# A change to a kernel

A Trainium2 kernel in raw Bass. Each change is traced through the code before it is run; then its result is given, and at the end why.

## The inputs

From the reference program:

~~~python
kernel_name = 'mk_conv_preact_d2_conv_nchw512_r4_e65bf3'
~~~

The reference program's inputs, by name, type and shape:

~~~text
x: float32 [32, 128, 56, 56]
L0_conv_w_offset: float32 [3, 1, 3]
L0_conv_w_deform: float32 [1, 1, 3]
L0_conv_b_deform: float32 [1]
L1_conv_k1_w: float32 [64, 128]
L1_conv_k1_b: float32 [64]
L1_conv_k1_g: float32 [64]
L1_conv_k1_be: float32 [64]
L1_conv_k1_m: float32 [64]
L1_conv_k1_v: float32 [64]
L1_conv_k2_w: float32 [64, 64]
L1_conv_k2_b: float32 [64]
L1_conv_k2_g: float32 [64]
L1_conv_k2_be: float32 [64]
L1_conv_k2_m: float32 [64]
L1_conv_k2_v: float32 [64]
L1_conv_q1_w: float32 [64, 128]
L1_conv_q1_b: float32 [64]
L1_conv_q1_g: float32 [64]
L1_conv_q1_be: float32 [64]
L1_conv_q1_m: float32 [64]
L1_conv_q1_v: float32 [64]
L1_conv_q2_w: float32 [64, 64]
L1_conv_q2_b: float32 [64]
L1_conv_q2_g: float32 [64]
L1_conv_q2_be: float32 [64]
L1_conv_q2_m: float32 [64]
L1_conv_q2_v: float32 [64]
L1_conv_v_w: float32 [64, 128]
L1_conv_v_b: float32 [64]
L1_conv_w_w: float32 [128, 64]
L1_conv_w_b: float32 [128]
~~~

## The kernel

This version passes the check below. Parts that the changes do not touch are left out, as marked.

~~~python
from contextlib import ExitStack
import concourse.bass as bass
from concourse import mybir
F32 = mybir.dt.float32
F32R = mybir.dt.float32r
I32 = mybir.dt.int32
ALU = mybir.AluOpType
ACT = mybir.ActivationFunctionType
P = 128
NIMG = 32
ROUND = 4
ROUNDS = (NIMG - 4) // ROUND
H = W = 56
HALO = 4
HD = 64
GN = 4
EPS = 1e-5
NEG = -1e30
LN3 = 1.0986122886681098
TAPS = 3
UNITS = 7
STRIPS = 7
SIDE = 8
UPIX = SIDE * SIDE
SPIX = UNITS * UPIX
CHUNKS = 8
BLOCKS = 8
PROWS = H + 2 * HALO
BPIX = PROWS * SIDE
PAIRS = 4
KEYS = 4 * UPIX
TILES = 25
BATCH = 448
RAWPIX = PROWS * W
RAWS = 4
RING = 5
EPAIRS = (TILES + 1) // 2
ESTRIPS = 4
BTYPES = 5
SCALE, TRANSPOSE, CONTEXT, FINAL = 1, 3, 5, 6
G_SLOT = [-11, -6, -4, 1, 3, 7, 10]
V_SLOT = [-8, -7, -4, -1, 3, 6, 10, 13]
CH = dict(stats=5, aggr=10, c1=11, d1=12, c2=14, d3=15, p3=15, c3=19, d4=20, a4=21, p4=21, d6=24,
          a6=24, d7=25, p7=25, c4=26, d9=27, p9=28, c5=29, d11=30, p11=30, pw=32, c6=33, d13=34,
          pb=36)
CHAIN_READS = ((2, "d1"), (4, "d3"), (7, "d4"), (11, "d9"), (13, "d11"), (16, "d13"))
STATS_PER_SLOT = 2
N_DG, N_PG, N_CG, N_AG = 16, 33 + 4 + 9, 6, 4
def half_tile(h):
    return divmod(h, UNITS)
def last_tile(s):
    return (UNITS * s + UNITS - 1) // 2
# ... lines 53 to 55 left out
    def __init__(self, offset, register=None):
        self.offset, self.register = offset, register
    def __add__(self, n):
        return Image(self.offset + n, self.register)
    def exists(self):
        return self.register is not None or 0 <= self.offset < NIMG
    def parity(self):
        return self.offset % 2
    def index(self):
        return self.offset if self.register is None else self.register * ROUND + self.offset
class Event:
    def __init__(self, sem, per, step=1):
        self.sem, self.per, self.step = sem, per, step
        self.before, self.here = 0, 0
    def next(self, n=1):
        self.here += n
        return self.sem
    def count(self, m, k):
        return max(0, m.offset // self.step * self.per + k - self.before)
    def end_part(self, rounds):
        self.before += self.here * rounds
        self.here = 0
def lagged(n, t, lag):
    return (n, t - lag) if t >= lag else (n + -1, t - lag + TILES)
def slots(first, last, drain=0, register=None):
# ... lines 81 to 85 left out
def build(nc, x, par, w1, w2, wv, wo, bo, bv, wg, out):
    with ExitStack() as ctx:
        def sb(name, shape, dt=F32):
            return ctx.enter_context(nc.sbuf_tensor(name, shape, dt))
        def sem(name):
            return ctx.enter_context(nc.semaphore(name))
        ident = sb("ident", [P, P])
        ones = sb("ones", [P, P])
        group_avg = sb("group_avg", [P, P])
        band = sb("band", [P, TAPS, P])
        conv = sb("conv", [P, TAPS, P])
        iota_i = sb("iota_i", [P, P], I32)
        iota_f = sb("iota_f", [P, P])
        base_i = sb("base_i", [P, TAPS], I32)
        base_f = sb("base_f", [P, TAPS])
        mhalf = sb("mhalf", [P, 2])
        mask = sb("mask", [P, 2, 2, SIDE, SIDE])
        edge = sb("edge", [P, 2, 2, SIDE, SIDE])
        inside = sb("inside", [P, 3, 3])
        edge_in = sb("edge_in", [P, 2, 2])
        par_s = sb("par_s", [P, 2, 5])
        bn_s = sb("bn_s", [P, 2])
        bn_t = sb("bn_t", [P, 2])
        bn_w = sb("bn_w", [P, 4, 2])
        w1_s = sb("w1_s", [P, P])
        w2_s = sb("w2_s", [P, P])
        wv_s = sb("wv_s", [P, P])
        wo_s = sb("wo_s", [P, P])
        bo_s = sb("bo_s", [P, 1])
        bv_s = sb("bv_s", [P, 1])
        wg_s = sb("wg_s", [P, 13])
        nbd = sb("nbd", [P, 1])
        w1T = sb("w1T", [P, P])
        w2T = sb("w2T", [P, P])
        woT = sb("woT", [P, P])
        wvoT = sb("wvoT", [P, P])
        bv_row = sb("bv_row", [P, P])
        wobv = sb("wobv", [P, P])
        raw = sb("raw", [P, RAWS, RAWPIX])
        xb = sb("xb", [P, PAIRS, CHUNKS, 2, UPIX])
# ... lines 126 to 135 left out
        qq = sb("qq", [P, TILES, P])
        kk = sb("kk", [P, BLOCKS, BPIX])
# ... lines 138 to 141 left out
        zs = sb("zs", [P, RING])
        rz = sb("rz", [P, RING])
        eT = sb("eT", [P, ESTRIPS * UNITS * 2 * UPIX])
        stats = sb("stats", [P, UNITS, 6])
# ... lines 146 to 149 left out
        diag = sb("diag", [P, P])
        pooled_row = sb("pooled_row", [P, P])
        junk = sb("junk", [P, P])
        ps_s = [ctx.enter_context(nc.psum_tensor(f"ps_s{i}", [P, 512], F32)) for i in range(2)]
        ps_t = [ctx.enter_context(nc.psum_tensor(f"ps_t{i}", [P, 512], F32)) for i in range(2)]
        ps_o = [ctx.enter_context(nc.psum_tensor(f"ps_o{i}", [P, 512], F32)) for i in range(2)]
        ps_p = ctx.enter_context(nc.psum_tensor("ps_p", [P, 512], F32))
        ps_v = ctx.enter_context(nc.psum_tensor("ps_v", [P, 512], F32))
# ... lines 158 to 160 left out
        in_par, in_w = sem("in_par"), sem("in_w")
        g_const = sem("g_const")
        g_bn = sem("g_bn")
        g_mask = sem("g_mask")
        v_zero = sem("v_zero")
        v_w = sem("v_w")
        t_w = sem("t_w")
        t_vo = sem("t_vo")
        v_tab = sem("v_tab")
        v_edge = sem("v_edge")
        copied = sem("copied")
        N_ID = 2
        N_BAND = N_ID + 1 + 3 + 4
        with nc.Block() as block:
            @block.sync
            def _(sp):
                sp.dma_start(par_s[:], par.rearrange("p (a b) -> p a b", a=2)).then_inc(in_par, 16)
                sp.dma_start(wg_s[:], wg.partition_broadcast(P)).then_inc(in_par, 16)
                sp.wait_ge(v_zero, 1)
                for s, d in ((w1_s[:], w1), (w2_s[0:HD, 0:HD], w2[0:HD, :]), (w2_s[HD:P, HD:P], w2[HD:P, :]), (wv_s[:], wv), (wo_s[:], wo), (bo_s[:], bo), (bv_s[:], bv)):
                    sp.dma_start(s, d).then_inc(in_w, 16)
                sp.wait_ge(g_mask, 1)
                sp.dma_start(mask[HD:P].rearrange("p a b c d -> p (a b c d)"),
                             mask[0:HD].rearrange("p a b c d -> p (a b c d)")).then_inc(copied, 16)
                sp.wait_ge(copied, 16)
            @block.gpsimd
            def _(gp):
                n = [0]
                def done(instruction):
                    n[0] += 1
                    instruction.then_inc(g_const, 1)
                    gp.wait_ge(g_const, n[0])
                done(gp.memset(ident[:], 0.0))
                done(gp.affine_select(out=ident[:], in_=ident[:], compare_op=ALU.not_equal, fill=1.0,
                                      base=0, pattern=[[-1, P]], channel_multiplier=1))
                done(gp.memset(ones[:], 1.0))
                g3 = group_avg[:].rearrange("p (a b) -> p a b", b=GN)
                done(gp.memset(group_avg[:], 1.0 / GN))
                done(gp.affine_select(out=g3, in_=g3, compare_op=ALU.is_ge, fill=0.0, base=0,
                                      pattern=[[-GN, P // GN], [0, GN]], channel_multiplier=1))
                done(gp.affine_select(out=g3, in_=g3, compare_op=ALU.is_ge, fill=0.0, base=GN - 1,
                                      pattern=[[GN, P // GN], [0, GN]], channel_multiplier=-1))
                done(gp.memset(band[:], 0.0))
                for j in range(TAPS):
                    done(gp.affine_select(out=band[:, j, :], in_=band[:, j, :], compare_op=ALU.not_equal,
                                          fill=1.0, base=1 - j, pattern=[[-1, P]], channel_multiplier=1))
                assert n[0] == N_BAND
                gp.wait_ge(in_par, 32)
                k = [0]
                def bn(instruction):
                    k[0] += 1
                    instruction.then_inc(g_bn, 1)
                    gp.wait_ge(g_bn, k[0])
                bn(gp.memset(mhalf[:], -0.5))
                bn(gp.tensor_scalar(bn_w[:, 0, :], par_s[:, :, 4], EPS, None, ALU.add))
                bn(gp.tensor_tensor(bn_w[:, 1, :], bn_w[:, 0, :], mhalf[:], ALU.pow))
                bn(gp.tensor_tensor(bn_w[:, 2, :], bn_w[:, 1, :], bn_w[:, 1, :], ALU.mult))
                bn(gp.tensor_tensor(bn_w[:, 2, :], bn_w[:, 2, :], bn_w[:, 0, :], ALU.mult))
                bn(gp.tensor_scalar(bn_w[:, 2, :], bn_w[:, 2, :], -0.5, 1.5, ALU.mult, ALU.add))
                bn(gp.tensor_tensor(bn_w[:, 1, :], bn_w[:, 1, :], bn_w[:, 2, :], ALU.mult))
                bn(gp.tensor_tensor(bn_s[:], bn_w[:, 1, :], par_s[:, :, 1], ALU.mult))
                bn(gp.tensor_tensor(bn_w[:, 3, :], par_s[:, :, 0], par_s[:, :, 3], ALU.subtract))
                bn(gp.tensor_tensor(bn_w[:, 3, :], bn_w[:, 3, :], bn_s[:], ALU.mult))
                bn(gp.tensor_tensor(bn_t[:], bn_w[:, 3, :], par_s[:, :, 2], ALU.add))
                bn(gp.tensor_scalar(nbd[:], wg_s[:, 12:13], -1.0, None, ALU.mult))
                done(gp.iota(iota_i[:], pattern=[[1, P]], base=0, channel_multiplier=0))
                done(gp.tensor_copy(iota_f[:], iota_i[:]))
                done(gp.iota(base_i[:], pattern=[[1, TAPS]], base=-1, channel_multiplier=1))
                done(gp.tensor_copy(base_f[:], base_i[:]))
                done(gp.memset(mask[:], NEG))
                taps = {(i * d, j * d) for d in (1, 2, 4) for i in (-1, 0, 1) for j in (-1, 0, 1)}
                for dr, dc in sorted(taps):
                    for half in range(2):
                        first = max(0, HALO + dc - SIDE * half)
                        last = min(SIDE, HALO + dc + SIDE - SIDE * half)
                        if first >= last:
                            continue
                        for i in range(2):
                            m = mask[0:HD, i, half, :, first:last]
                            done(gp.affine_select(out=m, in_=m, compare_op=ALU.not_equal,
                                                  fill=LN3 if dr == dc == 0 else 0.0,
                                                  base=SIDE * (HALO + dr - SIDE * i) - (SIDE * half + first - HALO - dc),
                                                  pattern=[[-SIDE, SIDE], [-1, last - first]],
                                                  channel_multiplier=1))
                gp.memset(zs[:], 1.0).then_inc(g_mask, 1)
            @block.vector
            def _(dve):
                nc.vector.memset(w2_s[:], 0.0).then_inc(v_zero, 1)
                nc.vector.memset(raw[:], 0.0)
                nc.vector.memset(xb[:], 0.0)
                nc.vector.memset(kk[:], 0.0)
                nc.vector.memset(qq[:], 0.0)
                nc.vector.memset(edge[:, 0], 0.0)
                nc.vector.memset(edge[:, 1], 1.0)
                nc.vector.memset(inside[:], 1.0).then_inc(v_edge, 1)
                dve.wait_ge(g_const, N_ID)
                dve.wait_ge(v_edge, 1)
                flat = junk[:].rearrange("p (h r c) -> p h r c", h=2, r=SIDE)
                eye = ident[:].rearrange("p (h r c) -> p h r c", h=2, r=SIDE)
                n = 1
                for k, (hs, rs, cs) in enumerate(((slice(0, 1), slice(0, SIDE), slice(0, HALO)),
                                                  (slice(1, 2), slice(0, SIDE), slice(HALO, SIDE)),
                                                  (slice(0, 2), slice(0, HALO), slice(0, SIDE)),
                                                  (slice(0, 2), slice(HALO, SIDE), slice(0, SIDE)))):
                    nc.vector.memset(junk[:], 1.0).then_inc(v_edge, 1)
                    dve.wait_ge(v_edge, n + 1)
                    nc.vector.memset(flat[:, hs, rs, cs], 0.0).then_inc(v_edge, 1)
                    dve.wait_ge(v_edge, n + 2)
                    nc.vector.scalar_tensor_tensor(diag[:], junk[:], 1.0, ident[:], ALU.mult, ALU.mult,
                                                   accum_out=edge_in[:, k // 2, k % 2:k % 2 + 1]).then_inc(v_edge, 1)
                    dve.wait_ge(v_edge, n + 3)
                    n += 3
                for r in range(3):
                    for c in range(3):
                        row = edge_in[:, 1, r // 2:r // 2 + 1]
                        column = edge_in[:, 0, c // 2:c // 2 + 1]
                        if r != 1 and c != 1:
                            nc.vector.tensor_tensor(inside[:, c, r:r + 1], row, column, ALU.mult).then_inc(v_edge, 1)
                            n += 1
                        elif r != 1 or c != 1:
                            nc.vector.tensor_copy(inside[:, c, r:r + 1], row if r != 1 else column).then_inc(v_edge, 1)
                            n += 1
                dve.wait_ge(v_edge, n)
                dve.wait_ge(g_bn, 12)
                dve.wait_ge(in_w, 7 * 16)
                nc.vector.tensor_scalar(w1_s[:], w1_s[:], bn_s[:, 0:1], None, ALU.mult).then_inc(v_w, 1)
                nc.vector.tensor_scalar(w2_s[:], w2_s[:], bn_s[:, 1:2], None, ALU.mult).then_inc(v_w, 1)
                dve.wait_ge(g_const, N_BAND)
                nc.vector.tensor_scalar(bv_row[:], ones[:], bv_s[:, 0:1], None, ALU.mult).then_inc(v_w, 1)
                for k in range(TAPS):
                    nc.vector.tensor_scalar(conv[:, k, :], band[:, 0, :], wg_s[:, 3 * k:3 * k + 1], None,
                                            ALU.mult).then_inc(v_w, 1)
                for j in (1, 2):
                    dve.wait_ge(v_w, 3 + 3 * j)
                    for k in range(TAPS):
                        nc.vector.scalar_tensor_tensor(conv[:, k, :], band[:, j, :],
                                                       wg_s[:, 3 * k + j:3 * k + j + 1], conv[:, k, :],
                                                       ALU.mult, ALU.add).then_inc(v_w, 1)
                dve.wait_ge(t_w, 1)
                nc.vector.tensor_copy(w1T[:], ps_p[:, 0:P]).then_inc(v_tab, 1)
                nc.vector.tensor_copy(w2T[:], ps_p[:, P:2 * P]).then_inc(v_tab, 1)
                nc.vector.tensor_copy(woT[:], ps_p[:, 2 * P:3 * P]).then_inc(v_tab, 1)
                dve.wait_ge(t_vo, 1)
                nc.vector.tensor_copy(wvoT[:], ps_v[:, 0:P]).then_inc(v_tab, 1)
                nc.vector.tensor_copy(wobv[:], ps_v[:, P:2 * P]).then_inc(v_tab, 1)
                dve.wait_ge(v_tab, 5)
            @block.tensor
            def _(pe):
                pe.wait_ge(g_const, N_ID)
                pe.wait_ge(v_w, 3)
                nc.tensor.transpose(ps_p[:, 0:P], w1_s[:], ident[:])
                nc.tensor.transpose(ps_p[:, P:2 * P], w2_s[:], ident[:])
                nc.tensor.transpose(ps_p[:, 2 * P:3 * P], wo_s[:], ident[:]).then_inc(t_w, 1)
                pe.wait_ge(v_tab, 3)
                nc.tensor.matmul(ps_v[:, 0:P], wv_s[0:HD, :], woT[0:HD, :], start=True, stop=True)
                nc.tensor.matmul(ps_v[:, P:2 * P], bv_row[0:HD, :], woT[0:HD, :], start=True,
                                 stop=True).then_inc(t_vo, 1)
        events = []
# ... lines 319 to 321 left out
        x_in = [event("x_in0", 16, 2), event("x_in1", 16, 2)]
# ... lines 323 to 342 left out
        bs_done = event("bs_done", UNITS)
        dg, pg, cg, ag = event("dg", N_DG), event("pg", N_PG), event("cg", N_CG), event("ag", N_AG)
        K_COPIES = [1, 1, 3, 1, 3, 1, 3]
# ... lines 346 to 351 left out
        def chain_at(n, t):
            for m, rel in ((n + 2, t), (n + 1, t + TILES)):
# ... lines 354 to 357 left out
        X_A, X_B, Y_A, Y_B = 24, 28, 32, 36
        def col(c, n=1):
            return g1[:, c:c + n]
        def images(first, last, drain=0, register=None):
            with nc.Block() as block:
                @block.sync
                def _(sp):
                    def load(m):
                        sp.wait_ge(stored[m.parity()].sem, stored[m.parity()].count(m + -4, 16))
                        sp.wait_ge(x_in[m.parity()].sem, x_in[m.parity()].count(m + -2, 16))
                        sp.dma_start(raw[:, m.offset % RAWS, HALO * W:(HALO + H) * W],
                                     x[m.index(), :, :]).then_inc(x_in[m.parity()].next(16), 16)
# ... lines 370 to 392 left out
                    def slot(n, t):
                        if t == 0 and (n + 2).exists():
                            load(n + 2)
                        m, k = lagged(n, t, FINAL)
# ... lines 397 to 410 left out
                def _(pe):
# ... lines 412 to 490 left out
                    def chain(m, at):
# ... lines 492 to 498 left out
                        def avg(k, src, ready, to):
                            pe.wait_ge(dg.sem, dg.count(m, ready))
                            nc.tensor.matmul(ps_v[:, to:to + 1], group_avg[:], src, start=True,
                                             stop=True).then_inc(cg.next(), 1)
                        if at == CH["c1"]:
                            avg(1, st[:, 0:1], 1, 0)
# ... lines 505 to 516 left out
                        if at == CH["c6"]:
# ... lines 518 to 520 left out
                            nc.tensor.matmul(ps_v[:, 2 * P:3 * P], ones[:], xb_diag[:], start=True,
                                             stop=True).then_inc(cg.next(), 1)
                    def slot(n, t):
                        if n.exists():
# ... lines 525 to 544 left out
                def _(act):
                    def exponentials(n, t):
# ... lines 547 to 605 left out
                def _(gp):
                    def chain(m, at):
                        def steps(first, *instructions):
                            for i, make in enumerate(instructions):
                                gp.wait_ge(pg.sem, pg.count(m, first + i))
# ... lines 611 to 691 left out
                    def slot(n, t):
                        for m, at in chain_at(n, t):
                            chain(m, at)
                        for m, rel in items_at(n, t):
                            for b in range(BLOCKS):
                                if rel == V_SLOT[b // 2 * 2] - 4 + b % 2:
                                    spread(m, b)
# ... lines 699 to 701 left out
                def _(dve):
                    def masked(n, t):
# ... lines 704 to 727 left out
                    def keys(m, g):
                        dve.wait_ge(qk_ps.sem, qk_ps.count(m, g + 1))
# ... lines 730 to 747 left out
                    def chain(m, at):
                        def step(k, instruction):
                            instruction.then_inc(dg.next(), 1)
                            dve.wait_ge(dg.sem, dg.count(m, k))
                        i = (at - CH["stats"]) * STATS_PER_SLOT
                        if i == 0:
                            dve.wait_ge(x_in[m.parity()].sem, x_in[m.parity()].count(m, 16))
                            dve.wait_ge(dg.sem, dg.count(m + -1, 1))
                        if 0 <= i < UNITS:
                            for u in range(i, min(i + STATS_PER_SLOT, UNITS)):
                                first = HALO * W + BATCH * u
                                nc.vector.bn_stats(stats[:, u, :], raw[:, m.offset % RAWS, first:first + BATCH]
                                                   ).then_inc(bs_done.next(), 1)
# ... lines 761 to 802 left out
                    def slot(n, t):
                        m, k = lagged(n, t, SCALE)
# ... lines 805 to 825 left out
        def restart(rounds=1):
            for ev in events:
                ev.end_part(rounds)
            with nc.Block() as block:
                @block.gpsimd
                def _(gp):
                    gp.sem_clear(range(events[0].sem.num, events[-1].sem.num + 1))
        images(-2, 1)
        restart()
        with nc.Fori(0, ROUNDS) as i:
            images(2, 1 + ROUND, register=i)
            restart(ROUNDS)
        images(NIMG - 2, NIMG - 1, drain=FINAL + 1)
def kernel(**inputs):
# ... lines 840 to 861 left out
    args = [nc.dram_tensor(k, t.shape, _mybir.dt.from_np(t.dtype), kind="ExternalInput").ap()
            for k, t in arrays.items()]
    args.append(nc.dram_tensor("out_0_dram", (NIMG, P, H * W), _mybir.dt.float32, kind="ExternalOutput").ap())
# ... lines 865 to 868 left out
~~~

## The check

Each version is built for the chip and then run in the instruction-level simulator with its race detector on. The run must end, and the outputs must be finite and agree with the reference within bounds. A version can fail by a data race, a semaphore race, a deadlock, NaN or inf, wrong values, a read of memory that it has not written, or a refusal by the build. The simulator fills memory that was never written with NaN and refuses most reads of bytes that still belong to an earlier tile.

## Change 1, to the kernel above

~~~diff
--- before.py
+++ after.py
@@ -40,11 +40,12 @@
 SCALE, TRANSPOSE, CONTEXT, FINAL = 1, 3, 5, 6
 G_SLOT = [-11, -6, -4, 1, 3, 7, 10]
 V_SLOT = [-8, -7, -4, -1, 3, 6, 10, 13]
-CH = dict(stats=5, aggr=10, c1=11, d1=12, c2=14, d3=15, p3=15, c3=19, d4=20, a4=21, p4=21, d6=24,
+STATS = {-11: (0, 1), 0: (2, 3), 7: (4, 5), 8: (6,)}
+LOAD = 10
+CH = dict(aggr=10, c1=11, d1=12, c2=14, d3=15, p3=15, c3=19, d4=20, a4=21, p4=21, d6=24,
           a6=24, d7=25, p7=25, c4=26, d9=27, p9=28, c5=29, d11=30, p11=30, pw=32, c6=33, d13=34,
           pb=36)
 CHAIN_READS = ((2, "d1"), (4, "d3"), (7, "d4"), (11, "d9"), (13, "d11"), (16, "d13"))
-STATS_PER_SLOT = 2
 N_DG, N_PG, N_CG, N_AG = 16, 33 + 4 + 9, 6, 4
 def half_tile(h):
     return divmod(h, UNITS)
@@ -99,8 +100,14 @@
         base_i = sb("base_i", [P, TAPS], I32)
         base_f = sb("base_f", [P, TAPS])
         mhalf = sb("mhalf", [P, 2])
+        zero = sb("zero", [P, 1])
+        where = sb("where", [P, 4])
+        apart = sb("apart", [P, 2, 16])
+        square = sb("square", [P, 2, 16])
+        none = sb("none", [P, 2, 16])
+        within = sb("within", [P, 2, 16])
+        cells = sb("cells", [P, 4, KEYS])
         mask = sb("mask", [P, 2, 2, SIDE, SIDE])
-        edge = sb("edge", [P, 2, 2, SIDE, SIDE])
         inside = sb("inside", [P, 3, 3])
         edge_in = sb("edge_in", [P, 2, 2])
         par_s = sb("par_s", [P, 2, 5])
@@ -161,160 +168,18 @@
         in_par, in_w = sem("in_par"), sem("in_w")
         g_const = sem("g_const")
         g_bn = sem("g_bn")
-        g_mask = sem("g_mask")
+        g_zs = sem("g_zs")
+        v_mask = sem("v_mask")
+        a_zero = sem("a_zero")
         v_zero = sem("v_zero")
         v_w = sem("v_w")
         t_w = sem("t_w")
         t_vo = sem("t_vo")
         v_tab = sem("v_tab")
         v_edge = sem("v_edge")
-        copied = sem("copied")
         N_ID = 2
-        N_BAND = N_ID + 1 + 3 + 4
-        with nc.Block() as block:
-            @block.sync
-            def _(sp):
-                sp.dma_start(par_s[:], par.rearrange("p (a b) -> p a b", a=2)).then_inc(in_par, 16)
-                sp.dma_start(wg_s[:], wg.partition_broadcast(P)).then_inc(in_par, 16)
-                sp.wait_ge(v_zero, 1)
-                for s, d in ((w1_s[:], w1), (w2_s[0:HD, 0:HD], w2[0:HD, :]), (w2_s[HD:P, HD:P], w2[HD:P, :]), (wv_s[:], wv), (wo_s[:], wo), (bo_s[:], bo), (bv_s[:], bv)):
-                    sp.dma_start(s, d).then_inc(in_w, 16)
-                sp.wait_ge(g_mask, 1)
-                sp.dma_start(mask[HD:P].rearrange("p a b c d -> p (a b c d)"),
-                             mask[0:HD].rearrange("p a b c d -> p (a b c d)")).then_inc(copied, 16)
-                sp.wait_ge(copied, 16)
-            @block.gpsimd
-            def _(gp):
-                n = [0]
-                def done(instruction):
-                    n[0] += 1
-                    instruction.then_inc(g_const, 1)
-                    gp.wait_ge(g_const, n[0])
-                done(gp.memset(ident[:], 0.0))
-                done(gp.affine_select(out=ident[:], in_=ident[:], compare_op=ALU.not_equal, fill=1.0,
-                                      base=0, pattern=[[-1, P]], channel_multiplier=1))
-                done(gp.memset(ones[:], 1.0))
-                g3 = group_avg[:].rearrange("p (a b) -> p a b", b=GN)
-                done(gp.memset(group_avg[:], 1.0 / GN))
-                done(gp.affine_select(out=g3, in_=g3, compare_op=ALU.is_ge, fill=0.0, base=0,
-                                      pattern=[[-GN, P // GN], [0, GN]], channel_multiplier=1))
-                done(gp.affine_select(out=g3, in_=g3, compare_op=ALU.is_ge, fill=0.0, base=GN - 1,
-                                      pattern=[[GN, P // GN], [0, GN]], channel_multiplier=-1))
-                done(gp.memset(band[:], 0.0))
-                for j in range(TAPS):
-                    done(gp.affine_select(out=band[:, j, :], in_=band[:, j, :], compare_op=ALU.not_equal,
-                                          fill=1.0, base=1 - j, pattern=[[-1, P]], channel_multiplier=1))
-                assert n[0] == N_BAND
-                gp.wait_ge(in_par, 32)
-                k = [0]
-                def bn(instruction):
-                    k[0] += 1
-                    instruction.then_inc(g_bn, 1)
-                    gp.wait_ge(g_bn, k[0])
-                bn(gp.memset(mhalf[:], -0.5))
-                bn(gp.tensor_scalar(bn_w[:, 0, :], par_s[:, :, 4], EPS, None, ALU.add))
-                bn(gp.tensor_tensor(bn_w[:, 1, :], bn_w[:, 0, :], mhalf[:], ALU.pow))
-                bn(gp.tensor_tensor(bn_w[:, 2, :], bn_w[:, 1, :], bn_w[:, 1, :], ALU.mult))
-                bn(gp.tensor_tensor(bn_w[:, 2, :], bn_w[:, 2, :], bn_w[:, 0, :], ALU.mult))
-                bn(gp.tensor_scalar(bn_w[:, 2, :], bn_w[:, 2, :], -0.5, 1.5, ALU.mult, ALU.add))
-                bn(gp.tensor_tensor(bn_w[:, 1, :], bn_w[:, 1, :], bn_w[:, 2, :], ALU.mult))
-                bn(gp.tensor_tensor(bn_s[:], bn_w[:, 1, :], par_s[:, :, 1], ALU.mult))
-                bn(gp.tensor_tensor(bn_w[:, 3, :], par_s[:, :, 0], par_s[:, :, 3], ALU.subtract))
-                bn(gp.tensor_tensor(bn_w[:, 3, :], bn_w[:, 3, :], bn_s[:], ALU.mult))
-                bn(gp.tensor_tensor(bn_t[:], bn_w[:, 3, :], par_s[:, :, 2], ALU.add))
-                bn(gp.tensor_scalar(nbd[:], wg_s[:, 12:13], -1.0, None, ALU.mult))
-                done(gp.iota(iota_i[:], pattern=[[1, P]], base=0, channel_multiplier=0))
-                done(gp.tensor_copy(iota_f[:], iota_i[:]))
-                done(gp.iota(base_i[:], pattern=[[1, TAPS]], base=-1, channel_multiplier=1))
-                done(gp.tensor_copy(base_f[:], base_i[:]))
-                done(gp.memset(mask[:], NEG))
-                taps = {(i * d, j * d) for d in (1, 2, 4) for i in (-1, 0, 1) for j in (-1, 0, 1)}
-                for dr, dc in sorted(taps):
-                    for half in range(2):
-                        first = max(0, HALO + dc - SIDE * half)
-                        last = min(SIDE, HALO + dc + SIDE - SIDE * half)
-                        if first >= last:
-                            continue
-                        for i in range(2):
-                            m = mask[0:HD, i, half, :, first:last]
-                            done(gp.affine_select(out=m, in_=m, compare_op=ALU.not_equal,
-                                                  fill=LN3 if dr == dc == 0 else 0.0,
-                                                  base=SIDE * (HALO + dr - SIDE * i) - (SIDE * half + first - HALO - dc),
-                                                  pattern=[[-SIDE, SIDE], [-1, last - first]],
-                                                  channel_multiplier=1))
-                gp.memset(zs[:], 1.0).then_inc(g_mask, 1)
-            @block.vector
-            def _(dve):
-                nc.vector.memset(w2_s[:], 0.0).then_inc(v_zero, 1)
-                nc.vector.memset(raw[:], 0.0)
-                nc.vector.memset(xb[:], 0.0)
-                nc.vector.memset(kk[:], 0.0)
-                nc.vector.memset(qq[:], 0.0)
-                nc.vector.memset(edge[:, 0], 0.0)
-                nc.vector.memset(edge[:, 1], 1.0)
-                nc.vector.memset(inside[:], 1.0).then_inc(v_edge, 1)
-                dve.wait_ge(g_const, N_ID)
-                dve.wait_ge(v_edge, 1)
-                flat = junk[:].rearrange("p (h r c) -> p h r c", h=2, r=SIDE)
-                eye = ident[:].rearrange("p (h r c) -> p h r c", h=2, r=SIDE)
-                n = 1
-                for k, (hs, rs, cs) in enumerate(((slice(0, 1), slice(0, SIDE), slice(0, HALO)),
-                                                  (slice(1, 2), slice(0, SIDE), slice(HALO, SIDE)),
-                                                  (slice(0, 2), slice(0, HALO), slice(0, SIDE)),
-                                                  (slice(0, 2), slice(HALO, SIDE), slice(0, SIDE)))):
-                    nc.vector.memset(junk[:], 1.0).then_inc(v_edge, 1)
-                    dve.wait_ge(v_edge, n + 1)
-                    nc.vector.memset(flat[:, hs, rs, cs], 0.0).then_inc(v_edge, 1)
-                    dve.wait_ge(v_edge, n + 2)
-                    nc.vector.scalar_tensor_tensor(diag[:], junk[:], 1.0, ident[:], ALU.mult, ALU.mult,
-                                                   accum_out=edge_in[:, k // 2, k % 2:k % 2 + 1]).then_inc(v_edge, 1)
-                    dve.wait_ge(v_edge, n + 3)
-                    n += 3
-                for r in range(3):
-                    for c in range(3):
-                        row = edge_in[:, 1, r // 2:r // 2 + 1]
-                        column = edge_in[:, 0, c // 2:c // 2 + 1]
-                        if r != 1 and c != 1:
-                            nc.vector.tensor_tensor(inside[:, c, r:r + 1], row, column, ALU.mult).then_inc(v_edge, 1)
-                            n += 1
-                        elif r != 1 or c != 1:
-                            nc.vector.tensor_copy(inside[:, c, r:r + 1], row if r != 1 else column).then_inc(v_edge, 1)
-                            n += 1
-                dve.wait_ge(v_edge, n)
-                dve.wait_ge(g_bn, 12)
-                dve.wait_ge(in_w, 7 * 16)
-                nc.vector.tensor_scalar(w1_s[:], w1_s[:], bn_s[:, 0:1], None, ALU.mult).then_inc(v_w, 1)
-                nc.vector.tensor_scalar(w2_s[:], w2_s[:], bn_s[:, 1:2], None, ALU.mult).then_inc(v_w, 1)
-                dve.wait_ge(g_const, N_BAND)
-                nc.vector.tensor_scalar(bv_row[:], ones[:], bv_s[:, 0:1], None, ALU.mult).then_inc(v_w, 1)
-                for k in range(TAPS):
-                    nc.vector.tensor_scalar(conv[:, k, :], band[:, 0, :], wg_s[:, 3 * k:3 * k + 1], None,
-                                            ALU.mult).then_inc(v_w, 1)
-                for j in (1, 2):
-                    dve.wait_ge(v_w, 3 + 3 * j)
-                    for k in range(TAPS):
-                        nc.vector.scalar_tensor_tensor(conv[:, k, :], band[:, j, :],
-                                                       wg_s[:, 3 * k + j:3 * k + j + 1], conv[:, k, :],
-                                                       ALU.mult, ALU.add).then_inc(v_w, 1)
-                dve.wait_ge(t_w, 1)
-                nc.vector.tensor_copy(w1T[:], ps_p[:, 0:P]).then_inc(v_tab, 1)
-                nc.vector.tensor_copy(w2T[:], ps_p[:, P:2 * P]).then_inc(v_tab, 1)
-                nc.vector.tensor_copy(woT[:], ps_p[:, 2 * P:3 * P]).then_inc(v_tab, 1)
-                dve.wait_ge(t_vo, 1)
-                nc.vector.tensor_copy(wvoT[:], ps_v[:, 0:P]).then_inc(v_tab, 1)
-                nc.vector.tensor_copy(wobv[:], ps_v[:, P:2 * P]).then_inc(v_tab, 1)
-                dve.wait_ge(v_tab, 5)
-            @block.tensor
-            def _(pe):
-                pe.wait_ge(g_const, N_ID)
-                pe.wait_ge(v_w, 3)
-                nc.tensor.transpose(ps_p[:, 0:P], w1_s[:], ident[:])
-                nc.tensor.transpose(ps_p[:, P:2 * P], w2_s[:], ident[:])
-                nc.tensor.transpose(ps_p[:, 2 * P:3 * P], wo_s[:], ident[:]).then_inc(t_w, 1)
-                pe.wait_ge(v_tab, 3)
-                nc.tensor.matmul(ps_v[:, 0:P], wv_s[0:HD, :], woT[0:HD, :], start=True, stop=True)
-                nc.tensor.matmul(ps_v[:, P:2 * P], bv_row[0:HD, :], woT[0:HD, :], start=True,
-                                 stop=True).then_inc(t_vo, 1)
+        N_IOTA = N_ID + 1 + 4
+        N_BAND = N_IOTA + 3 + 4
         events = []
         def event(name, per, step=1):
             events.append(Event(sem(name), per, step))
@@ -350,7 +215,7 @@
                 if m.exists():
                     yield m, rel
         def chain_at(n, t):
-            for m, rel in ((n + 2, t), (n + 1, t + TILES)):
+            for m, rel in ((n + 3, t - TILES), (n + 2, t), (n + 1, t + TILES)):
                 if m.exists():
                     yield m, rel
         D, SQ, VE, R, T0, PL, POS, ZS, EX, GATE, RG, M1, AV, D1, SQ1, VE1, R1, BM, M1G = (
@@ -362,6 +227,13 @@
             with nc.Block() as block:
                 @block.sync
                 def _(sp):
+                    sp.dma_start(par_s[:], par.rearrange("p (a b) -> p a b", a=2)).then_inc(in_par, 16)
+                    sp.dma_start(wg_s[:], wg.partition_broadcast(P)).then_inc(in_par, 16)
+                    def weights():
+                        sp.wait_ge(v_zero, 1)
+                        for s, d in ((w1_s[:], w1), (w2_s[0:HD, 0:HD], w2[0:HD, :]), (w2_s[HD:P, HD:P], w2[HD:P, :]),
+                                     (wv_s[:], wv), (wo_s[:], wo), (bo_s[:], bo), (bv_s[:], bv)):
+                            sp.dma_start(s, d).then_inc(in_w, 16)
                     def load(m):
                         sp.wait_ge(stored[m.parity()].sem, stored[m.parity()].count(m + -4, 16))
                         sp.wait_ge(x_in[m.parity()].sem, x_in[m.parity()].count(m + -2, 16))
@@ -391,8 +263,11 @@
                         sp.dma_start(v[0:HD, s, :, :], v[HD:P, s - 1, :, :]).then_inc(v_copied.next(16), 16)
                         sp.dma_start(v[HD:P, s, :, :], v[0:HD, s + 1, :, :]).then_inc(v_copied.next(16), 16)
                     def slot(n, t):
-                        if t == 0 and (n + 2).exists():
+                        if n.offset == first and t == 0:
                             load(n + 2)
+                            weights()
+                        if t == LOAD and (n + 3).exists():
+                            load(n + 3)
                         m, k = lagged(n, t, FINAL)
                         if k == TILES - 1 and m.exists():
                             store(m)
@@ -501,6 +376,7 @@
                             nc.tensor.matmul(ps_v[:, to:to + 1], group_avg[:], src, start=True,
                                              stop=True).then_inc(cg.next(), 1)
                         if at == CH["c1"]:
+                            pe.wait_ge(g_const, N_BAND)
                             avg(1, st[:, 0:1], 1, 0)
                         if at == CH["c2"]:
                             avg(2, col(SQ), 3, 1)
@@ -520,7 +396,25 @@
                             nc.tensor.matmul(ps_v[:, P:2 * P], yb_row[:], wvoT[:], start=True, stop=True)
                             nc.tensor.matmul(ps_v[:, 2 * P:3 * P], ones[:], xb_diag[:], start=True,
                                              stop=True).then_inc(cg.next(), 1)
+                    def tables(t):
+                        if t == CH["c2"] + 1:
+                            pe.wait_ge(g_const, N_ID)
+                            pe.wait_ge(v_w, 3)
+                            nc.tensor.transpose(ps_p[:, 0:P], w1_s[:], ident[:])
+                            nc.tensor.transpose(ps_p[:, P:2 * P], w2_s[:], ident[:])
+                            nc.tensor.transpose(ps_p[:, 2 * P:3 * P], wo_s[:], ident[:]).then_inc(t_w, 1)
+                        if t == CH["c3"] - 1:
+                            pe.wait_ge(v_tab, 3)
+                            pe.wait_ge(dg.sem, dg.count(Image(0), 4))
+                            nc.tensor.matmul(ps_v[:, 0:P], wv_s[0:HD, :], woT[0:HD, :], start=True, stop=True)
+                            nc.tensor.matmul(ps_v[:, P:2 * P], bv_row[0:HD, :], woT[0:HD, :], start=True,
+                                             stop=True).then_inc(t_vo, 1)
+                        if t == CH["c3"]:
+                            pe.wait_ge(v_w, 12)
+                            pe.wait_ge(v_tab, 5)
                     def slot(n, t):
+                        if n.offset == first:
+                            tables(t)
                         if n.exists():
                             scores(n, t)
                         m, k = lagged(n, t, TRANSPOSE)
@@ -543,6 +437,13 @@
                         slot(n, t)
                 @block.scalar
                 def _(act):
+                    act.wait_ge(v_zero, 2)
+                    for to in (qq[:].rearrange("p a b -> p (a b)"), kk[:].rearrange("p a b -> p (a b)"),
+                               xb[:].rearrange("p a b c d -> p (a b c d)")):
+                        nc.scalar.activation(to, zero[:].to_broadcast([P, to.shape[1]]),
+                                             ACT.Copy).then_inc(a_zero, 1)
+                    act.wait_ge(g_zs, 1)
+                    act.wait_ge(a_zero, 1)
                     def exponentials(n, t):
                         i = t % RING
                         act.wait_ge(z_done.sem, z_done.count(n, t + 1))
@@ -604,6 +505,50 @@
                         slot(n, t)
                 @block.gpsimd
                 def _(gp):
+                    n = [0]
+                    def done(instruction):
+                        n[0] += 1
+                        instruction.then_inc(g_const, 1)
+                        gp.wait_ge(g_const, n[0])
+                    done(gp.memset(ident[:], 0.0))
+                    done(gp.affine_select(out=ident[:], in_=ident[:], compare_op=ALU.not_equal, fill=1.0,
+                                          base=0, pattern=[[-1, P]], channel_multiplier=1))
+                    done(gp.memset(ones[:], 1.0))
+                    done(gp.iota(iota_i[:], pattern=[[1, P]], base=0, channel_multiplier=0))
+                    done(gp.tensor_copy(iota_f[:], iota_i[:]))
+                    done(gp.iota(base_i[:], pattern=[[1, TAPS]], base=-1, channel_multiplier=1))
+                    done(gp.tensor_copy(base_f[:], base_i[:]))
+                    g3 = group_avg[:].rearrange("p (a b) -> p a b", b=GN)
+                    done(gp.memset(group_avg[:], 1.0 / GN))
+                    done(gp.affine_select(out=g3, in_=g3, compare_op=ALU.is_ge, fill=0.0, base=0,
+                                          pattern=[[-GN, P // GN], [0, GN]], channel_multiplier=1))
+                    done(gp.affine_select(out=g3, in_=g3, compare_op=ALU.is_ge, fill=0.0, base=GN - 1,
+                                          pattern=[[GN, P // GN], [0, GN]], channel_multiplier=-1))
+                    done(gp.memset(band[:], 0.0))
+                    for j in range(TAPS):
+                        done(gp.affine_select(out=band[:, j, :], in_=band[:, j, :], compare_op=ALU.not_equal,
+                                              fill=1.0, base=1 - j, pattern=[[-1, P]], channel_multiplier=1))
+                    assert n[0] == N_BAND
+                    gp.wait_ge(in_par, 32)
+                    k = [0]
+                    def bn(instruction):
+                        k[0] += 1
+                        instruction.then_inc(g_bn, 1)
+                        gp.wait_ge(g_bn, k[0])
+                    bn(gp.memset(mhalf[:], -0.5))
+                    bn(gp.tensor_scalar(bn_w[:, 0, :], par_s[:, :, 4], EPS, None, ALU.add))
+                    bn(gp.tensor_tensor(bn_w[:, 1, :], bn_w[:, 0, :], mhalf[:], ALU.pow))
+                    bn(gp.tensor_tensor(bn_w[:, 2, :], bn_w[:, 1, :], bn_w[:, 1, :], ALU.mult))
+                    bn(gp.tensor_tensor(bn_w[:, 2, :], bn_w[:, 2, :], bn_w[:, 0, :], ALU.mult))
+                    bn(gp.tensor_scalar(bn_w[:, 2, :], bn_w[:, 2, :], -0.5, 1.5, ALU.mult, ALU.add))
+                    bn(gp.tensor_tensor(bn_w[:, 1, :], bn_w[:, 1, :], bn_w[:, 2, :], ALU.mult))
+                    bn(gp.tensor_tensor(bn_s[:], bn_w[:, 1, :], par_s[:, :, 1], ALU.mult))
+                    bn(gp.tensor_tensor(bn_w[:, 3, :], par_s[:, :, 0], par_s[:, :, 3], ALU.subtract))
+                    bn(gp.tensor_tensor(bn_w[:, 3, :], bn_w[:, 3, :], bn_s[:], ALU.mult))
+                    bn(gp.tensor_tensor(bn_t[:], bn_w[:, 3, :], par_s[:, :, 2], ALU.add))
+                    bn(gp.tensor_scalar(nbd[:], wg_s[:, 12:13], -1.0, None, ALU.mult))
+                    gp.memset(zs[:], 1.0).then_inc(g_zs, 1)
+                    gp.wait_ge(a_zero, 3)
                     def chain(m, at):
                         def steps(first, *instructions):
                             for i, make in enumerate(instructions):
@@ -700,6 +645,110 @@
                         slot(n, t)
                 @block.vector
                 def _(dve):
+                    nc.vector.memset(w2_s[:], 0.0).then_inc(v_zero, 1)
+                    nc.vector.memset(zero[:], 0.0).then_inc(v_zero, 1)
+                    nc.vector.memset(raw[:, :, 0:HALO * W], 0.0)
+                    nc.vector.memset(raw[:, :, (HALO + H) * W:], 0.0).then_inc(v_zero, 1)
+                    nc.vector.memset(inside[:], 1.0).then_inc(v_edge, 1)
+                    dve.wait_ge(g_const, N_ID)
+                    dve.wait_ge(v_edge, 1)
+                    flat = junk[:].rearrange("p (h r c) -> p h r c", h=2, r=SIDE)
+                    eye = ident[:].rearrange("p (h r c) -> p h r c", h=2, r=SIDE)
+                    n = 1
+                    for k, (hs, rs, cs) in enumerate(((slice(0, 1), slice(0, SIDE), slice(0, HALO)),
+                                                      (slice(1, 2), slice(0, SIDE), slice(HALO, SIDE)),
+                                                      (slice(0, 2), slice(0, HALO), slice(0, SIDE)),
+                                                      (slice(0, 2), slice(HALO, SIDE), slice(0, SIDE)))):
+                        nc.vector.memset(junk[:], 1.0).then_inc(v_edge, 1)
+                        dve.wait_ge(v_edge, n + 1)
+                        nc.vector.memset(flat[:, hs, rs, cs], 0.0).then_inc(v_edge, 1)
+                        dve.wait_ge(v_edge, n + 2)
+                        nc.vector.scalar_tensor_tensor(diag[:], junk[:], 1.0, ident[:], ALU.mult, ALU.mult,
+                                                       accum_out=edge_in[:, k // 2, k % 2:k % 2 + 1]).then_inc(v_edge, 1)
+                        dve.wait_ge(v_edge, n + 3)
+                        n += 3
+                    for r in range(3):
+                        for c in range(3):
+                            row = edge_in[:, 1, r // 2:r // 2 + 1]
+                            column = edge_in[:, 0, c // 2:c // 2 + 1]
+                            if r != 1 and c != 1:
+                                nc.vector.tensor_tensor(inside[:, c, r:r + 1], row, column, ALU.mult).then_inc(v_edge, 1)
+                                n += 1
+                            elif r != 1 or c != 1:
+                                nc.vector.tensor_copy(inside[:, c, r:r + 1], row if r != 1 else column).then_inc(v_edge, 1)
+                                n += 1
+                    dve.wait_ge(v_edge, n)
+                    outer = [P, 2, SIDE, SIDE]
+                    steps = [0]
+                    def made(instruction):
+                        steps[0] += 1
+                        instruction.then_inc(v_mask, 1)
+                        dve.wait_ge(v_mask, steps[0])
+                    dve.wait_ge(g_const, N_IOTA)
+                    row, column, upper, eighth = (where[:, i:i + 1] for i in range(4))
+                    number = base_f[:, 1:2]
+                    made(nc.vector.scalar_tensor_tensor(square[:, 0, 1:16], iota_f[:, 1:16], float(SIDE),
+                                                        number.to_broadcast([P, 15]), ALU.mult, ALU.is_le,
+                                                        accum_out=eighth))
+                    made(nc.vector.tensor_scalar(upper, number, float(HD), None, ALU.is_ge))
+                    made(nc.vector.scalar_tensor_tensor(column, eighth, -float(SIDE), number, ALU.mult, ALU.add))
+                    made(nc.vector.scalar_tensor_tensor(row, upper, -float(SIDE), eighth, ALU.mult, ALU.add))
+                    nc.vector.tensor_scalar(apart[:, 0, :], iota_f[:, 0:16], row, float(HALO), ALU.subtract,
+                                            ALU.subtract).then_inc(v_mask, 1)
+                    steps[0] += 1
+                    made(nc.vector.tensor_scalar(apart[:, 1, :], iota_f[:, 0:16], column, float(HALO), ALU.subtract,
+                                                 ALU.subtract))
+                    made(nc.vector.tensor_tensor(square[:], apart[:], apart[:], ALU.mult))
+                    made(nc.vector.tensor_scalar(none[:], square[:], 0.0, None, ALU.is_equal))
+                    flat = [a[:].rearrange("p a b -> p (a b)") for a in (square, none, within)]
+                    made(nc.vector.scalar_tensor_tensor(flat[2], flat[0], 1.0, flat[1], ALU.is_equal, ALU.add))
+                    for d in (2, 4):
+                        made(nc.vector.scalar_tensor_tensor(flat[2], flat[0], float(d * d), flat[2],
+                                                            ALU.is_equal, ALU.add))
+                    def cross(k, a, op):
+                        for i in range(2):
+                            rows = a[:, 0, SIDE * i:SIDE * (i + 1)].unsqueeze(1).unsqueeze(3).to_broadcast(outer)
+                            columns = a[:, 1, :].rearrange("p (h c) -> p h c", h=2).unsqueeze(2).to_broadcast(outer)
+                            to = cells[:, k, P * i:P * (i + 1)].rearrange("p (h r c) -> p h r c", h=2, r=SIDE)
+                            nc.vector.tensor_tensor(to, rows, columns, op).then_inc(v_mask, 1)
+                            steps[0] += 1
+                    cross(0, within, ALU.mult)
+                    cross(1, square, ALU.is_equal)
+                    cross(2, none, ALU.max)
+                    cross(3, none, ALU.mult)
+                    dve.wait_ge(v_mask, steps[0])
+                    made(nc.vector.tensor_tensor(cells[:, 1, :], cells[:, 1, :], cells[:, 2, :], ALU.max))
+                    made(nc.vector.tensor_tensor(cells[:, 0, :], cells[:, 0, :], cells[:, 1, :], ALU.mult))
+                    made(nc.vector.tensor_scalar(cells[:, 0, :], cells[:, 0, :], -NEG, NEG, ALU.mult, ALU.add))
+                    made(nc.vector.scalar_tensor_tensor(mask[:].rearrange("p a b c d -> p (a b c d)"),
+                                                        cells[:, 3, :], LN3, cells[:, 0, :], ALU.mult, ALU.add))
+                    def tables(t):
+                        if t == CH["d1"] + 1:
+                            dve.wait_ge(g_bn, 12)
+                            dve.wait_ge(in_w, 7 * 16)
+                            nc.vector.tensor_scalar(w1_s[:], w1_s[:], bn_s[:, 0:1], None, ALU.mult).then_inc(v_w, 1)
+                            nc.vector.tensor_scalar(w2_s[:], w2_s[:], bn_s[:, 1:2], None, ALU.mult).then_inc(v_w, 1)
+                            nc.vector.tensor_scalar(bv_row[:], ones[:], bv_s[:, 0:1], None, ALU.mult).then_inc(v_w, 1)
+                        if t == CH["d3"] + 1:
+                            dve.wait_ge(g_const, N_BAND)
+                            for k in range(TAPS):
+                                nc.vector.tensor_scalar(conv[:, k, :], band[:, 0, :], wg_s[:, 3 * k:3 * k + 1], None,
+                                                        ALU.mult).then_inc(v_w, 1)
+                            for j in (1, 2):
+                                dve.wait_ge(v_w, 3 + 3 * j)
+                                for k in range(TAPS):
+                                    nc.vector.scalar_tensor_tensor(conv[:, k, :], band[:, j, :],
+                                                                   wg_s[:, 3 * k + j:3 * k + j + 1], conv[:, k, :],
+                                                                   ALU.mult, ALU.add).then_inc(v_w, 1)
+                            dve.wait_ge(t_w, 1)
+                            nc.vector.tensor_copy(w1T[:], ps_p[:, 0:P]).then_inc(v_tab, 1)
+                            nc.vector.tensor_copy(w2T[:], ps_p[:, P:2 * P]).then_inc(v_tab, 1)
+                            nc.vector.tensor_copy(woT[:], ps_p[:, 2 * P:3 * P]).then_inc(v_tab, 1)
+                        if t == CH["d3"] + 2:
+                            dve.wait_ge(t_vo, 1)
+                            nc.vector.tensor_copy(wvoT[:], ps_v[:, 0:P]).then_inc(v_tab, 1)
+                            nc.vector.tensor_copy(wobv[:], ps_v[:, P:2 * P]).then_inc(v_tab, 1)
+                            dve.wait_ge(v_tab, 5)
                     def masked(n, t):
                         i = t % RING
                         dve.wait_ge(s_done.sem, s_done.count(n, t + 1))
@@ -726,6 +775,7 @@
                             ps_o[(STRIPS * n.parity() + s) % 2][:, 0:SPIX].rearrange("p (r c) -> p r c", c=SIDE),
                             ALU.mult, ALU.add).then_inc(o_done.next(), 1)
                     def keys(m, g):
+                        dve.wait_ge(a_zero, 3)
                         dve.wait_ge(qk_ps.sem, qk_ps.count(m, g + 1))
                         dve.wait_ge(s_done.sem, s_done.count(m + -1, last_tile(min(g + 1, STRIPS - 1)) + 1))
                         a = kk[0:HD, g, HALO * SIDE + HALO:HALO * SIDE + HALO + 1]
@@ -749,15 +799,13 @@
                         def step(k, instruction):
                             instruction.then_inc(dg.next(), 1)
                             dve.wait_ge(dg.sem, dg.count(m, k))
-                        i = (at - CH["stats"]) * STATS_PER_SLOT
-                        if i == 0:
-                            dve.wait_ge(x_in[m.parity()].sem, x_in[m.parity()].count(m, 16))
-                            dve.wait_ge(dg.sem, dg.count(m + -1, 1))
-                        if 0 <= i < UNITS:
-                            for u in range(i, min(i + STATS_PER_SLOT, UNITS)):
-                                first = HALO * W + BATCH * u
-                                nc.vector.bn_stats(stats[:, u, :], raw[:, m.offset % RAWS, first:first + BATCH]
-                                                   ).then_inc(bs_done.next(), 1)
+                        for u in STATS.get(at, ()):
+                            if u == 0:
+                                dve.wait_ge(x_in[m.parity()].sem, x_in[m.parity()].count(m, 16))
+                                dve.wait_ge(dg.sem, dg.count(m + -1, 1))
+                            first = HALO * W + BATCH * u
+                            nc.vector.bn_stats(stats[:, u, :], raw[:, m.offset % RAWS, first:first + BATCH]
+                                               ).then_inc(bs_done.next(), 1)
                         if at == CH["aggr"]:
                             dve.wait_ge(bs_done.sem, bs_done.count(m, UNITS))
                             dve.wait_ge(dg.sem, dg.count(m, 0))
@@ -801,6 +849,8 @@
                             step(15, nc.vector.tensor_tensor(d_row[:], ps_v[:, P:2 * P], wobv[:], ALU.add))
                             step(16, nc.vector.tensor_copy(r_row[:], ps_v[:, 2 * P:3 * P]))
                     def slot(n, t):
+                        if n.offset == first:
+                            tables(t)
                         m, k = lagged(n, t, SCALE)
                         if m.exists():
                             reciprocals(m, k)
@@ -823,19 +873,7 @@
                                 values(m, V_SLOT.index(rel))
                     for n, t in slots(first, last, drain, register):
                         slot(n, t)
-        def restart(rounds=1):
-            for ev in events:
-                ev.end_part(rounds)
-            with nc.Block() as block:
-                @block.gpsimd
-                def _(gp):
-                    gp.sem_clear(range(events[0].sem.num, events[-1].sem.num + 1))
-        images(-2, 1)
-        restart()
-        with nc.Fori(0, ROUNDS) as i:
-            images(2, 1 + ROUND, register=i)
-            restart(ROUNDS)
-        images(NIMG - 2, NIMG - 1, drain=FINAL + 1)
+        images(-2, NIMG - 1, drain=FINAL + 1)
 def kernel(**inputs):
     import numpy as _np
     import concourse.bacc as _bacc
~~~

### Trace

1. The diff in order.
 - `STATS` replaces `stats` and `STATS_PER_SLOT`; `LOAD = 10` is new.
 - Small SBUF tensors `zero`, `where`, `apart`, `square`, `none`, `within`, `cells` are added; `edge` goes.
 - Semaphores `g_zs`, `v_mask`, `a_zero` are added; `g_mask` and `copied` go. `N_IOTA` is 7 and `N_BAND` 14.
 - The set-up Block is removed, and its work moves into the engine streams of `images`.
 - `chain_at` gains `(n + 3, t - TILES)`.
 - SP: loads of `par`, `wg`, image 0 and weights come first; `load(n + 3)` runs at t = 10.
 - PE: `tables` uses `ps_p` and `ps_v`.
 - ACT zeroes `qq`, `kk`, `xb`.
 - GpSimd: constants, batch norm and `zs`.
 - DVE: pads of `raw`, `inside`, the mask and `tables`; `bn_stats` is placed by `STATS`.
 - `restart` and the Fori go, leaving one `images(-2, NIMG - 1, ...)`.

2. Constants. GpSimd counts ident 2, ones 3, iota and copies 4 to 7, group_avg 8 to 10, band 11 to 14. These match `N_IOTA` and `N_BAND`, so the assert holds. `base_f[:, 1:2]` is -1 + 1 + p = p, and DVE waits for `N_IOTA` before reading it. Both operands are written by then.

3. Mask arithmetic. `eighth` counts k in 1..15 with 8k <= p, that is p // 8. For p = 77, `eighth` = 9, `upper` = 1, `column` = 77 - 72 = 5, `row` = 1. `apart` is j - row - 4 and j - column - 4. `within` marks squares 0, 1, 4, 16. Equal squares or one zero give the allowed taps. An allowed cell becomes 1e30 - 1e30 = 0, and any other NEG; the centre adds LN3. Each dependent step waits on `v_mask`. `square[:, 0, 0]` is not read before the full write to `square`. The mask values agree with the old ones.

4. Zeroing. ACT waits for `v_zero` 2, which the in-order DVE reaches after `zero` is written. The three activations raise `a_zero` to 3; GpSimd and `keys` wait for 3. ACT itself waits only for 1; whether its own later writes meet `kk` or `xb` lies in left-out lines. `w2_s` is zeroed before `v_zero` 1, which SP awaits before the weight loads. The weight path is ordered.

5. `raw`. The old code zeroed all of it before the block ended. The new code zeroes only rows 0 to 3 and 60 to 63, as `0:HALO * W` and `(HALO + H) * W:`. The interior is filled by the `load` DMA, so every interior reader must be ordered after `x_in`.

6. Who waits before the statistics? The printed code is `for u in STATS.get(at, ()):`, with `dve.wait_ge(x_in...)` only under `if u == 0`. Unit 0 exists only in the entry `-11: (0, 1)`. A steady image, m = 1: `chain_at` with n = -2, t = 14 gives (n + 3, -11), so the wait and units 0 and 1 run. Units 2 and 3 follow at rel 0, then 4 and 5 at rel 7 and 6 at rel 8. Its load was issued at n = -2, t = 10. That image is covered, and m = 31 at n = 28 is likewise.

7. Image 0: does rel = -11 occur? `(n + 3, t - TILES)` gives m = 0 only at n = -3; `(n + 2, t)` and `(n + 1, t + TILES)` give non-negative rel. The call is `images(-2, ...)`. The body of `slots` is left out, but SP treats `n.offset == first and t == 0` as the place to load `n + 2`, which is image 0 for n = -2, and the old calls (-2..1), (2..5), (30, 31) tile the range by whole images from `first`. Nothing printed produces n = -3. So image 0 never runs units 0 and 1, and never executes the `x_in` wait under `u == 0`.

8. First contact. At n = -2, t = 0, DVE reaches `chain(Image(0), 0)` and issues `bn_stats` for units 2 and 3. They read `raw[:, 0, 1120:1568]` and `[1568:2016]`. The writer is the DMA `load(Image(0))` into columns 224 to 3360 of the same slot, announced on `x_in[0]`. Could an earlier DVE wait imply it? DVE waited on `g_const` up to 7, `v_edge` and `v_mask`. GpSimd reaches `g_const` 7 before `gp.wait_ge(in_par, 32)`, and `in_par` belongs to other DMAs anyway. `in_w` and `g_bn` are awaited by DVE only in `tables` at t = CH["d1"] + 1 = 13. No chain leads from `x_in[0]` to DVE by t = 0. The Trainium skill's DMA page says only the full completion semaphore tells that data has landed. The read of `raw` slot 0 and the DMA write are unordered. In time the DMA may well have landed during the mask work, which makes an unwritten read less likely, yet the order is still missing. Units 4, 5 and 6 at t = 7 and 8 have the same hole.

9. The count. At t = 10, `aggr` waits for `bs_done` >= count(0, 7) = 7. Increments so far are 2 + 2 + 1 = 5. The next two come from image 1 at t = 14 on the same DVE stream, behind the wait. DVE therefore stops there for ever if the run goes on. This is later in the stream than step 8.

10. The other moves. PE `tables` at t = 15 and 18, and DVE at 13, 16 and 17, pair through `v_w`, `t_w`, `v_tab`, `t_vo`. At t = 16 DVE needs the `t_w` that PE gives after `v_w` 3; no cycle appears there. The PE matmul into `ps_v` waits for `dg` 4. With no restart, counts run absolute from 0, and `before` stays 0, consistent with `count`. None of this is reached past step 9.

11. Weighing. Two faults share one cause, the missing rel -11 for image 0. The unordered read of `raw` comes at t = 0, before the hang at t = 10, and holds on every schedule as a missing order. The forecast is a race report on `raw`, with a hang as the next candidate, and a read of unwritten bytes if the load is late.

Verdict before the run: it fails with a data race (chance of passing: 4 in 100).

### Result

The version failed with a data race.

~~~text
RaceCondition: Single-core race (core 0)
READ(raw) without proper synchronization with prior op WRITE(raw) that updates x_in0 to 16, but this READ only waited on x_in0 >= 0. The prior op is SDMA packets on HWDGE queue of SP (qSPDynamicHW) engines 0,1,2,3,4,5,6,7,8,9,10,11,12,13,14,15 (#2 on engine 0).
Prior Instruction I-56 :  SP DMACopy wait:S[x_in0]>=0 out=[dt.float32@raw_set+224:[[14336, 128], [1, 3136]]] in=[dt.float32@in_x_dram_set:[[3136, 128], [1, 3136]]] queue=qSPDynamicHW mode=Copy oob_is_err=True cce_op=AluOpType.bypass single_packet=False ant_dge_precooked=True  update:S[x_in0]+=16
Current Instruction I-23266 : DVE BNStats wait:S[v_mask]>=23 out=[dt.float32@stats_set+12:[[42, 128], [1, 6]]] in=[dt.float32@raw_set+1120:[[14336, 128], [1, 448]]]  update:S[bs_done]++1
~~~

## Trying a fix

Steps 7 and 8 found this: I-56 is `load` of image 0, raising `x_in0` to 16. I-23266 reads `raw` from 1120, unit 2, after `v_mask` 23 only. Image 0 needs units 0 and 1 first, with their wait, which also cures step 9's count.

~~~diff
--- before.py
+++ after.py
@@ -800,5 +800,5 @@
                             instruction.then_inc(dg.next(), 1)
                             dve.wait_ge(dg.sem, dg.count(m, k))
-                        for u in STATS.get(at, ()):
+                        for u in (range(4) if m.offset == at == 0 else STATS.get(at, ())):
                             if u == 0:
                                 dve.wait_ge(x_in[m.parity()].sem, x_in[m.parity()].count(m, 16))
~~~

At rel 0 image 0 now runs units 0 to 3, and unit 0 brings the wait for `x_in0` 16, which orders the later units too. `bs_done` reaches 4 + 2 + 1 = 7 before `aggr`. Images 1 to 31 keep their schedule. The risk is a fault past t = 10 that this one hid: the moved tables, the zeroing by ACT, or a left-out reader that relied on the removed block or restart. Chance of passing: 72 in 100.

The patched version passed the check.

The pass confirms that the wait and the seven units of image 0 suffice, and that the moved tables and zeroing hide no second fault the check can see; the patched version was not run on a chip. It cures the fault and puts image 0's first four units into one slot; the other images keep the spread of the change. The cause's "after `v_mask` 23 only" is too narrow: DVE had also waited on `g_const` and `v_edge`.

## Why change 1 failed

The message reports a read of `raw` that is not ordered after the write. For a DMA write a wait for its completion count gives that order, made by the reader or passed on to it through a chain of other waits, and here there is none. The Trainium skill's DMA page says that only the full 16 means the data has landed. Before the change, the wait stood at `CH["stats"]`, slot 5, which every image reaches, image 0 at n = -2, t = 5. After the change it stands with unit 0 at slot -11, which image 0 never reaches.

A chip would be harmed too: nothing orders the DMA with the read, and DVE would then hang on `bs_done` (not run).

The trace in hindsight. The forecast was right. Steps 6 to 8 decided it, and they hold. Recounting `v_mask` gives 11 + 8 + 4 = 23, as printed, so DVE had finished the mask code when it issued the read. The race at unit 2 bears out that `slots` gives no earlier pass for image 0, which step 7 inferred without its left-out body. Step 4 left ACT's own later writes open on left-out lines; the pass shows no fault there. The second fault, step 9's `bs_done` stall, was not reached in the failing run.

To carry over. When a pipelined stage is moved to an earlier relative slot and its only wait hangs on the first piece, check that the first image reaches that slot, or give that image its first pieces elsewhere; otherwise both the wait and its share of the count vanish.
